# A change to a kernel

A Trainium2 kernel in Tile for eight cores. Each change is traced through the code before it is run; then its result is given, and at the end why.

## The inputs

From the reference program:

~~~python
kernel_name = 'mk_seq_preln_d1_jaxref_r4_4f9719'
~~~

The reference program's inputs, by name, type and shape, before any split over the cores:

~~~text
L0_attn_x: bfloat16 [8, 512, 256]
L0_attn_Wq: bfloat16 [256, 256]
L0_attn_bq: bfloat16 [256]
L0_attn_Wk: bfloat16 [256, 256]
L0_attn_bk: bfloat16 [256]
L0_attn_Wv: bfloat16 [256, 256]
L0_attn_bv: bfloat16 [256]
L0_attn_Wo: bfloat16 [256, 256]
L0_attn_bo: bfloat16 [256]
L0_ffn_gate_w: bfloat16 [16, 256]
L0_ffn_Wg: bfloat16 [16, 1024, 256]
L0_ffn_Wu: bfloat16 [16, 1024, 256]
L0_ffn_Wd: bfloat16 [16, 256, 1024]
L0_ffn_Sg: bfloat16 [512, 256]
L0_ffn_Su: bfloat16 [512, 256]
L0_ffn_Sd: bfloat16 [256, 512]
~~~

## The kernel

This version passes the check below.

~~~python
import numpy as np
import ml_dtypes
from concourse import mybir
import concourse.bass as bass
AF = mybir.ActivationFunctionType
ALU = mybir.AluOpType
AX = mybir.AxisListType
BF = mybir.dt.bfloat16
F32 = mybir.dt.float32
I32 = mybir.dt.int32
ALL = ("core_a", "core_b", "hbm")
RG = [list(range(8))]
NEG = -1.0e30
ROW = 144
T_SEARCH = 16
PASSES = 4
def input_shard_spec():
    return {
        "L0_attn_x": (ALL, None, None),
        "L0_ffn_Wg": (ALL, None, None),
        "L0_ffn_Wu": (ALL, None, None),
        "L0_ffn_Wd": (ALL, None, None),
    }
def _const_tables():
    p = np.arange(128)[:, None]
    cols, off = {"A": [], "B": [], "C": []}, {}
    def put(tb, name, a):
        off[name] = (tb, sum(c.shape[1] for c in cols[tb]), a.shape[1])
        cols[tb].append(a.astype(np.float32))
    put("A", "ident", (p == np.arange(128)[None]).astype(np.float32))
    put("A", "bm", (p // 16 == np.arange(8)[None]).astype(np.float32))
    put("A", "bm4", ((p % 64) // 16 == np.arange(4)[None]).astype(np.float32))
    put("A", "e0", np.repeat((p == 0), 16, 1).astype(np.float32))
    put("A", "ones", np.ones((128, 128)))
    c = np.arange(130)[None]
    r = p % 64
    band = np.where(c < 65, (c == 0) | (c - 1 >= r), (c == 65) | (c - 66 <= r))
    for name in ("mid", "0", "3"):
        hs = []
        for half in range(2):
            ok = band
            if name == "0":
                ok = ok & ~((c == 0) & ((half == 0) | (r == 0)))
                if half == 0:
                    ok = ok & ~((c > 0) & (c < 65))
            if name == "3" and half == 1:
                ok = ok & ~(c > 65)
            hs.append(np.where(ok, 0, NEG))
        put("B", "ms_" + name, np.concatenate(hs, 1))
    vb = np.zeros((128, 272))
    for i in range(16):
        vb[i, i * 17:(i + 1) * 17] = 1
    put("B", "vbm", vb)
    put("C", "tri", (p < np.arange(128)[None]).astype(np.float32))
    put("C", "pcol", p.astype(np.float32))
    put("C", "iv", np.repeat(np.arange(32), 32)[None].repeat(128, 0))
    put("C", "iu", np.repeat(np.arange(16), 32)[None].repeat(128, 0))
    put("C", "jj", np.arange(32)[None].repeat(128, 0))
    return {k: np.concatenate(v, 1).astype(ml_dtypes.bfloat16) for k, v in cols.items()}, off
def kernel(tc, ins, outs):
    nc = tc.nc
    V, S, G, PE = nc.vector, nc.scalar, nc.gpsimd, nc.tensor
    ET = mybir.EngineType
    x_in = ins["L0_attn_x"]
    out = outs[0]
    tabs, off = _const_tables()
    ctab = {k: nc.inline_tensor(v, name="ctab" + k) for k, v in tabs.items()}
    fio = np.zeros((128, 2 * T_SEARCH), np.float32)
    fio[:] = np.tile(np.arange(T_SEARCH), 2)[None]
    ftab = nc.inline_tensor(fio, name="ftab")
    em = np.zeros((8, 128, 2, 16), np.float32)
    for c in range(8):
        for e in range(2):
            em[c, :, e, 2 * c + e] = 1.0
    etab = nc.inline_tensor(em.reshape(8, 128, 32), name="etab")
    pid = nc.sync.partition_id()
    from contextlib import ExitStack
    with ExitStack() as st:
        sb = st.enter_context(tc.tile_pool(name="sb", bufs=1))
        wk = st.enter_context(tc.tile_pool(name="wk", bufs=2))
        ps = st.enter_context(tc.tile_pool(name="ps", bufs=1, space=bass.MemoryType.PSUM))
        dr = st.enter_context(tc.tile_pool(name="dr", bufs=1, space=bass.MemoryType.DRAM))
        def T(shape, dt, name):
            return sb.tile(shape, dt, name=name)
        def psS(dt=F32):
            return ps.tile([128, 512 if dt == F32 else 1024], dt, name="psS", tag="S", bufs=5)
        def psX(dt=F32):
            return ps.tile([128, 512 if dt == F32 else 1024], dt, name="psX", tag="mx", bufs=2)
        def psO(dt=F32):
            return ps.tile([128, 512 if dt == F32 else 1024], dt, name="psO", tag="O", bufs=1)
        def psM(dt=F32):
            flip[0] ^= 1
            return psX(dt) if flip[0] else psO(dt)
        flip = [0]
        S.preload_act_table_set("natural_log_exp_and_others")
        xt = T([128, 4, 256], BF, "xt")
        W = {n: T([128, 2, 256], BF, n) for n in ("Wq", "Wk", "Wv", "Wo")}
        cts = {k: T([128, v.shape[1]], BF, "ct" + k) for k, v in tabs.items()}
        bqc = T([128, 2], BF, "bqc")
        brow = T([1, 2, 256], BF, "brow")
        gw = T([16, 256], BF, "gw")
        ft = T([128, 2 * T_SEARCH], F32, "ft")
        emask = T([128, 2, 16], F32, "emask")
        def ldw(eng, n):
            eng.dma_start(out=W[n][:], in_=ins["L0_attn_" + n].rearrange("(k p) d -> p k d", p=128))
        nc.sync.dma_start(out=xt[:], in_=x_in[0].rearrange("(t p) d -> p t d", p=128))
        S.dma_start(out=cts["A"][:], in_=ctab["A"][:])
        ldw(nc.sync, "Wk")
        ldw(S, "Wq")
        nc.sync.dma_start(out=bqc[:], in_=ins["L0_attn_bq"][:].rearrange("(g p) -> p g", p=128))
        ldw(nc.sync, "Wv")
        S.dma_start(out=cts["B"][:], in_=ctab["B"][:])
        for i, n in enumerate(("bv", "bo")):
            nc.sync.dma_start(out=brow[:, i, :], in_=ins["L0_attn_" + n][:].unsqueeze(0))
        ldw(nc.sync, "Wo")
        nc.sync.dma_start(out=gw[:], in_=ins["L0_ffn_gate_w"][:])
        nc.sync.dma_start(out=ft[:], in_=ftab[:])
        nc.sync.dma_start(out=emask[:].rearrange("p a b -> p (a b)"), in_=etab[bass.ds(pid, 1)].rearrange("o p c -> (o p) c"))
        def C(name, rows=128):
            tb, o, n = off[name]
            return cts[tb][0:rows, o:o + n]
        ident, ones = C("ident"), C("ones")
        iof = ft[:, 0:2 * T_SEARCH]
        SgT = T([128, 2, 512], BF, "SgT")
        SuT = T([128, 2, 512], BF, "SuT")
        SdT = T([128, 4, 256], BF, "SdT")
        WgT = [T([128, 2, 1024], BF, f"WgT{e}") for e in range(2)]
        WuT = [T([128, 2, 1024], BF, f"WuT{e}") for e in range(2)]
        WdT = [T([128, 8, 256], BF, f"WdT{e}") for e in range(2)]
        ctr = [dr.tile([8, 4, 128, 256], BF, name=f"ctr{e}") for e in range(2)]
        ctr_flat = [c[:].rearrange("r t p d -> (r t p d)").rearrange("(a p f) -> a p f", p=128, f=2048) for c in ctr]
        zz = T([128, 2048], BF, "zz")
        late = [(SgT, ins["L0_ffn_Sg"][:]), (SuT, ins["L0_ffn_Su"][:]), (SdT, ins["L0_ffn_Sd"][:])]
        for e in range(2):
            late += [(WgT[e], ins["L0_ffn_Wg"][e]), (WuT[e], ins["L0_ffn_Wu"][e]), (WdT[e], ins["L0_ffn_Wd"][e])]
        def late_dma(n):
            for _ in range(n):
                if late:
                    a, b = late.pop(0)
                    nc.sync.dma_start_transpose(out=a[:], in_=b)
        def late_zero(a):
            nc.sync.dma_start(out=ctr_flat[a // 4][a % 4], in_=zz[:])
        KT = T([128, 2, 512], BF, "KT")
        KM = T([128, 2, 4, 640], BF, "KM")
        eps = T([128, 1], F32, "eps")
        Q016 = T([128, 48], BF, "Q016")
        Va = T([128, 4, 272], BF, "Va")
        Vs = T([128, 5, 272], BF, "Vs")
        VR = T([128, 2, 4, 16, 17], BF, "VR")
        cb = T([128, 6], F32, "cb")
        V.memset(eps[:], 1e-5)
        G.tensor_copy(cb[:, 2:6], C("bm4"))
        G.tensor_scalar(cb[:, 0:2], bqc[:], 0.25, None, op0=ALU.mult)
        G.memset(KM[:, :, :, 0:64], 0.0); G.memset(KM[:, :, :, 576:640], 0.0)
        G.memset(Q016[:], 0.0)
        G.memset(VR[:], 0.0)
        G.memset(zz[:], 0.0)
        G.memset(Va[:].rearrange("p t (h d) -> p t h d", d=17)[:, :, :, 16:17], 1.0)
        G.memset(Vs[0:64, 0, :], 0.0); G.memset(Vs[64:128, 4, :], 0.0)
        man = st.enter_context(ExitStack())
        man.enter_context(tc.manual_schedule(engines={ET.PE, ET.Activation, ET.DVE, ET.SP}))
        late_dma(6)
        wz = T([128, 512], BF, "wz")
        V.memset(wz[:], 0.0)
        pw_ = psX()
        for _ in range(12):
            PE.matmul(pw_[:], lhsT=wz[:, 0:128], rhs=wz[:], start=True, stop=True)
        def layernorm_stats(src, mv, t, pfx):
            s6 = wk.tile([128, 6], F32, name=pfx + "s6")
            V.bn_stats(s6[:], src)
            V.bn_aggr(mv[:, t, :], s6[:])
        def rstd_of(mv, rstd, sl):
            l = wk.tile([128, 4], F32, name="lnv")
            S.activation(l[:, sl], mv[:, sl, 1], AF.Ln, bias=eps[:])
            S.activation(rstd[:, sl], l[:, sl], AF.Exp, scale=-0.5)
        mv1, rs1 = T([128, 4, 2], F32, "mv1"), T([128, 4], F32, "rs1")
        xn = T([128, 4, 256], BF, "xn")
        for t in range(4):
            layernorm_stats(xt[:, t, :], mv1, t, "a")
            rstd_of(mv1, rs1, slice(t, t + 1))
        for t in range(4):
            V.tensor_scalar(xn[:, t, :], xt[:, t, :], mv1[:, t, 0:1], rs1[:, t:t + 1], op0=ALU.subtract, op1=ALU.mult)
        xnT = T([128, 2, 512], BF, "xnT")
        pt = psM(BF)
        for t in range(4):
            for k in range(2):
                PE.transpose(pt[:, k * 512 + t * 128:k * 512 + t * 128 + 128], xn[:, t, k * 128:(k + 1) * 128], ident)
        V.tensor_copy(xnT[:].rearrange("p k t -> p (k t)"), pt[:])
        QT = T([128, 2, 512], BF, "QT")
        orow = C("ones", 1)
        def qk(g):
            pq = [psS(), psS()]
            for which, n in enumerate(("Wk", "Wq")):
                for k in range(2):
                    PE.matmul(pq[which][:], lhsT=W[n][:, k, g * 128:(g + 1) * 128], rhs=xnT[:, k, :], start=(k == 0), stop=(k == 1))
            S.activation(KT[:, g, :], pq[0][:], AF.Copy)
            S.activation(QT[:, g, :], pq[1][:], AF.Identity, scale=0.25, bias=cb[:, g:g + 1])
        def kmask(g, r0):
            for r in range(r0, r0 + 2):
                V.tensor_scalar(KM[:, g, r, 64:576], KT[:, g, :], cb[:, 2 + r:3 + r], None, op0=ALU.mult)
        va4, vs4 = Va[:].rearrange("p t (h d) -> p t h d", d=17), Vs[:].rearrange("p t (h d) -> p t h d", d=17)
        def vproj(tp):
            pv = psS().rearrange("p (i c) -> p i c", c=256)
            for ti in range(2):
                t = 2 * tp + ti
                for k in range(2):
                    PE.matmul(pv[:, ti, :], lhsT=xnT[:, k, t * 128:(t + 1) * 128], rhs=W["Wv"][:, k, :], start=(k == 0), stop=False)
                PE.matmul(pv[:, ti, :], lhsT=orow, rhs=brow[:, 0, :], start=False, stop=True)
            S.activation(va4[:, 2 * tp:2 * tp + 2, :, 0:16], pv.rearrange("p t (h d) -> p t h d", d=16), AF.Copy)
        def vshift():
            nc.sync.dma_start(out=Vs[0:64, 1:5, :], in_=Va[64:128, 0:4, :])
            nc.sync.dma_start(out=Vs[64:128, 0:4, :], in_=Va[0:64, 0:4, :])
            G.tensor_copy(VR[0:64, 1, 0:3, 0::2], va4[0:64, 1:4, 0::2])
            G.tensor_copy(VR[64:128, 0, 1:4, 1::2], va4[64:128, 0:3, 1::2])
            G.tensor_copy(VR[0:64, 0, :, 0::2], vs4[0:64, 1:5, 0::2])
            G.tensor_copy(VR[64:128, 1, :, 1::2], vs4[64:128, 0:4, 1::2])
        bm = C("bm")
        V0 = T([16, 272], BF, "V0")
        m0, l0, rl0 = T([16, 1], F32, "m0"), T([16, 1], F32, "l0"), T([16, 1], F32, "rl0")
        P0 = T([16, 512], BF, "P0")
        P0T = T([128, 64], BF, "P0T")
        T0 = T([16, 272], BF, "T0")
        row0 = T([1, 272], BF, "row0")
        gwT = T([128, 2, 16], BF, "gwT")
        sgw = T([128, 16], F32, "sgw")
        def pre_v0():
            pv0 = psX()
            PE.matmul(pv0[0:16, 0:272], lhsT=C("e0"), rhs=Va[:, 0], start=True, stop=True)
            V.tensor_tensor(V0[:], pv0[0:16, 0:272], C("vbm", 16), op=ALU.mult)
        def pre_a():
            V.tensor_tensor(Q016[:].rearrange("p (g x) -> p g x", x=24)[:, :, 0:8], QT[:, :, 0:1].to_broadcast([128, 2, 8]), bm.unsqueeze(1).to_broadcast([128, 2, 8]), op=ALU.mult)
        def pre_b():
            p = psX()
            for g in range(2):
                PE.matmul(p[0:16, :], lhsT=Q016[:, g * 16:(g + 1) * 16], rhs=KT[:, g, :], start=(g == 0), stop=(g == 1))
            V.tensor_reduce(m0[:], p[0:16, :], axis=AX.X, op=ALU.max, negate=True)
            S.activation(P0[:], p[0:16, :], AF.Exp, bias=m0[:], accum_out=l0[:])
            V.reciprocal(rl0[:], l0[:])
        def pre_c():
            p = psX(BF)
            for kb in range(4):
                PE.transpose(p[:, kb * 16:(kb + 1) * 16], P0[:, kb * 128:(kb + 1) * 128], ident[0:16, 0:16])
            V.tensor_copy(P0T[:], p[:, 0:64])
        def pre_d():
            p = psX()
            for kb in range(4):
                PE.matmul(p[0:16, 0:272], lhsT=P0T[:, kb * 16:(kb + 1) * 16], rhs=Va[:, kb], start=(kb == 0), stop=(kb == 3))
            V.scalar_tensor_tensor(T0[:], p[0:16, 0:272], rl0[:], C("vbm", 16), op0=ALU.mult, op1=ALU.mult)
        def pre_e():
            p = psX()
            PE.matmul(p[0:1, 0:272], lhsT=ones[0:16, 0:1], rhs=T0[:], start=True, stop=True)
            V.tensor_copy(row0[:], p[0:1, 0:272])
        def pre_gw():
            pgw = psX(BF)
            for k in range(2):
                PE.transpose(pgw[:, 16 * k:16 * k + 16], gw[:, k * 128:(k + 1) * 128], ident[0:16, 0:16])
            V.tensor_copy(gwT[:].rearrange("p k e -> p (k e)"), pgw[:, 0:32])
        def pre_sgw():
            p = psX()
            for k in range(2):
                PE.matmul(p[:, 0:16], lhsT=ones, rhs=gwT[:, k, :], start=(k == 0), stop=(k == 1))
            V.tensor_copy(sgw[:], p[:, 0:16])
        Sp, nms, sgs, ls, PTs, Os, pgTs = {}, {}, {}, {}, {}, {}, {}
        def s_chunk(c):
            b, q4 = c // 4, c % 4
            G8, j0 = q4 // 2, 2 * (q4 % 2)
            if q4 == 0:
                nms[b] = wk.tile([128, 16], F32, name="nm")
                sgs[b] = wk.tile([128, 16], F32, name="sg")
            mk = C("ms_0" if b == 0 else ("ms_3" if b == 3 else "ms_mid")).rearrange("p (h a c) -> p h a c", h=2, c=65)
            p = [psS(), psS()]
            Sp[c] = p
            for hf in range(2):
                for i in range(2):
                    PE.matmul(p[i][64 * hf:64 * hf + 64, :].rearrange("p (j a c) -> p j a c", j=2, c=128)[:, :, :, 0:65],
                              lhsT=ident[64 * i:64 * i + 64, 64 * i:64 * i + 64], rhs=mk[64 * i:64 * i + 64, hf].unsqueeze(1).to_broadcast([64, 2, 2, 65]),
                              start=True, stop=False, skip_group_check=True, tile_position=(64 * i, 64 * hf))
            for j in range(2):
                for hf in range(2):
                    for i in range(2):
                        k0 = 128 * b + 64 * hf
                        PE.matmul(p[i][64 * hf:64 * hf + 64, j * 256 + 1:j * 256 + 193],
                                  lhsT=QT[64 * i:64 * i + 64, G8, k0:k0 + 64], rhs=KM[64 * i:64 * i + 64, G8, j0 + j, k0:k0 + 192],
                                  start=False, stop=True, skip_group_check=True, tile_position=(64 * i, 64 * hf))
            for i in range(2):
                PE.matmul(p[i][:, 0:512:256], lhsT=QT[64 * i:64 * i + 64, G8, 128 * b:128 * b + 128], rhs=KM[64 * i:64 * i + 64, G8, j0:j0 + 2, 64],
                          start=False, stop=True, skip_group_check=True, tile_position=(64 * i, 0))
            nm, sg = [t[b][:, 8 * G8:8 * G8 + 8].rearrange("p (i x) -> p i x", x=4)[:, :, j0:j0 + 2] for t in (nms, sgs)]
            for i in range(2):
                V.tensor_reduce(nm[:, i], p[i][:].rearrange("p (j c) -> p j c", c=256)[:, :, 0:193], axis=AX.X, op=ALU.max, negate=True)
                V.tensor_tensor(sg[:, i], p[i][:, 0:512:256], nm[:, i], op=ALU.add)
        def e_chunk(c):
            b, q4 = c // 4, c % 4
            P = wk.tile([128, 768], BF, name="P", bufs=3)
            for rr in range(4):
                i, j = rr // 2, rr % 2
                h = 8 * (q4 // 2) + 2 * (q4 % 2) + 4 * i + j
                S.activation(P[:, rr * 192:(rr + 1) * 192], Sp[c][i][:, j * 256 + 1:j * 256 + 193], AF.Exp, bias=nms[b][:, h:h + 1])
            PT = wk.tile([128, 6, 128], BF, name="PT", bufs=4)
            PTs[c] = PT
            if c < 14:
                nc.sync.dma_start_transpose(out=PT[:], in_=P[:])
            else:
                Pl[c] = P
            if q4 == 3:
                pgb = wk.tile([128, 16], BF, name="pgb")
                S.activation(pgb[:], sgs[b][:], AF.Exp)
                pgTs[b] = pgb
        def p_tr(c):
            p = [psS(BF), psS(BF)]
            for i in range(6):
                PE.transpose(p[i // 3][:, (i % 3) * 128:(i % 3 + 1) * 128], Pl[c][:, i * 128:(i + 1) * 128], ident)
            V.tensor_copy(PTs[c][:, 0:3, :].rearrange("p a q -> p (a q)"), p[0][:, 0:384])
            if c == 14:
                V.tensor_copy(PTs[c][:, 3:6, :].rearrange("p a q -> p (a q)"), p[1][:, 0:384])
            else:
                S.activation(PTs[c][:, 3:6, :].rearrange("p a q -> p (a q)"), p[1][:, 0:384], AF.Copy)
        Pl = {}
        def pg_fin(b):
            p = psX(BF)
            PE.transpose(p[0:16, 0:128], pgTs[b][:], ident)
            t = wk.tile([16, 128], BF, name="pgT")
            V.tensor_copy(t[:], p[0:16, 0:128])
            pgTs[b] = t
        def pv_chunk(c):
            b, q4 = c // 4, c % 4
            PT = PTs[c]
            if q4 == 0:
                Os[b] = psO()
            O = Os[b]
            for pr in range(2):
                he = 8 * (q4 // 2) + 2 * (q4 % 2) + 4 * pr
                ho = he + 1
                ce, co = slice(he * 17, he * 17 + 17), slice(ho * 17, ho * 17 + 17)
                for hf in range(2):
                    vt = Vs[:, b] if hf == 0 else Va[:, b]
                    PE.matmul(O[64 * hf:64 * hf + 64, ce], lhsT=PT[:, 3 * pr, 64 * hf:64 * hf + 64], rhs=vt[:, ce], start=(q4 == 0 and pr == 0), stop=True, skip_group_check=True, tile_position=(0, 64 * hf))
                for hf in range(2):
                    vt = Va[:, b] if hf == 0 else Vs[:, b + 1]
                    PE.matmul(O[64 * hf:64 * hf + 64, co], lhsT=PT[:, 3 * pr + 2, 64 * hf:64 * hf + 64], rhs=vt[:, co], start=False, stop=True, skip_group_check=True, tile_position=(0, 64 * hf))
                for hf in range(2):
                    PE.matmul(O[64 * hf:64 * hf + 64, he * 17:he * 17 + 34], lhsT=PT[:, 3 * pr + 1, 64 * hf:64 * hf + 64], rhs=VR[:, hf, b, he:he + 2].rearrange("p h d -> p (h d)"), start=False, stop=True, skip_group_check=True, tile_position=(0, 64 * hf))
            if q4 == 3:
                PE.matmul(O[:, 0:272], lhsT=pgTs[b][:], rhs=V0[:], start=False, stop=True, skip_group_check=True)
        x1 = T([128, 4, 256], F32, "x1")
        mv2, rs2 = T([128, 4, 2], F32, "mv2"), T([128, 4], F32, "rs2")
        xr = T([128, 4, ROW], F32, "xr")
        xn2T = T([128, 2, 512], BF, "xn2T")
        sc = T([128, 4, 16], F32, "sc")
        scs = T([128, 8, 4, 2], F32, "scs")
        ons, ots, los = {}, {}, {}
        def tail0(b):
            On = wk.tile([128, 256], BF, name="On")
            O3 = Os[b][:, 0:272].rearrange("p (h d) -> p h d", d=17)
            rec = wk.tile([128, 16, 1], F32, name="rec")
            V.reciprocal(rec[:], O3[:, :, 16:17])
            V.tensor_tensor(On[:].rearrange("p (h d) -> p h d", d=16), O3[:, :, 0:16], rec[:].to_broadcast([128, 16, 16]), op=ALU.mult)
            if b == 0:
                V.tensor_copy(On[0:1, :].rearrange("p (h d) -> p h d", d=16), row0[:].rearrange("p (h d) -> p h d", d=17)[:, :, 0:16])
            ons[b] = On
        def tail1(b):
            pT = psX(BF)
            for k in range(2):
                PE.transpose(pT[:, k * 128:(k + 1) * 128], ons[b][:, k * 128:(k + 1) * 128], ident)
            OT = wk.tile([128, 2, 128], BF, name="OT")
            cp(b, OT[:].rearrange("p k q -> p (k q)"), pT[:, 0:256])
            ots[b] = OT
        def cp(b, o, i):
            if b < 2:
                V.tensor_copy(o, i)
            else:
                S.activation(o, i, AF.Copy)
        def tail2(b):
            pw = psX()
            PE.matmul(pw[:, 0:256], lhsT=orow, rhs=brow[:, 1, :], start=True, stop=False)
            for k in range(2):
                PE.matmul(pw[:, 0:256], lhsT=ots[b][:, k, :], rhs=W["Wo"][:, k, :], start=False, stop=(k == 1))
            V.tensor_tensor(x1[:, b, :], xt[:, b, :], pw[:, 0:256], op=ALU.add)
            xhi = wk.tile([128, 256], BF, name="xhi")
            xlo = wk.tile([128, 256], BF, name="xlo")
            (S.activation(xhi[:], x1[:, b, :], AF.Copy) if b >= 2 else G.tensor_copy(xhi[:], x1[:, b, :]))
            s6 = wk.tile([128, 6], F32, name="bs6")
            V.bn_stats(s6[:], x1[:, b, :])
            E = V if b >= 2 else G
            E.tensor_tensor(xlo[:], x1[:, b, :], xhi[:], op=ALU.subtract)
            V.bn_aggr(mv2[:, b, :], s6[:])
            rstd_of(mv2, rs2, slice(b, b + 1))
            los[b] = (xhi, xlo)
        def tail3(b):
            px = psX(BF)
            for i, t in enumerate(los[b]):
                for k in range(2):
                    PE.transpose(px[:, 256 * i + k * 128:256 * i + (k + 1) * 128], t[:, k * 128:(k + 1) * 128], ident)
            xT = wk.tile([128, 2, 2, 128], BF, name="xT")
            V.tensor_copy(xT[:].rearrange("p a k q -> p (a k q)"), px[:, 0:512])
            los[b] = xT
        def tail4(b):
            pl = psX()
            for a in range(2):
                for k in range(2):
                    PE.matmul(pl[:, 0:16], lhsT=los[b][:, a, k, :], rhs=gwT[:, k, :], start=(a == 0 and k == 0), stop=(a == 1 and k == 1))
            u = wk.tile([128, 16], F32, name="u")
            V.scalar_tensor_tensor(u[:], sgw[:], mv2[:, b, 0:1], pl[:, 0:16], op0=ALU.mult, op1=ALU.subtract)
            lm, nr = wk.tile([128, 1], F32, name="lm"), wk.tile([128, 1], F32, name="nr")
            V.tensor_scalar(nr[:], rs2[:, b:b + 1], -1.0, None, op0=ALU.mult)
            V.tensor_reduce(lm[:], u[:], axis=AX.X, op=ALU.min)
            V.tensor_tensor(lm[:], lm[:], rs2[:, b:b + 1], op=ALU.mult)
            ex = wk.tile([128, 16], F32, name="ex")
            es = wk.tile([128, 1], F32, name="es")
            S.activation(ex[:], u[:], AF.Exp, bias=lm[:], scale=nr[:], accum_out=es[:])
            er = wk.tile([128, 1], F32, name="er")
            V.reciprocal(er[:], es[:])
            V.tensor_scalar(scs[:, :, b, :], ex[:].rearrange("p (s e) -> p s e", e=2), er[:], None, op0=ALU.mult)
            G.tensor_scalar(xr[:, b, 128:144], ex[:], er[:], None, op0=ALU.mult)
        def tail5(b):
            E = V if b >= 2 else G
            E.tensor_scalar(xr[:, b, 0:128].bitcast(BF), x1[:, b, :], mv2[:, b, 0:1], rs2[:, b:b + 1], op0=ALU.subtract, op1=ALU.mult)
        def tail6(b):
            px = psX(BF)
            for k in range(2):
                PE.transpose(px[:, k * 128:(k + 1) * 128], xr[:, b, k * 64:(k + 1) * 64].bitcast(BF), ident)
            cp(b, xn2T[:, :, 128 * b:128 * b + 128], px[:, 0:256].rearrange("p (k q) -> p k q", q=128))
        PVL = 4
        sched = {}
        def at(step, f, *a):
            sched.setdefault(step, []).append((f, a))
        at(0, kmask, 0, 2)
        at(0, qk, 1)
        at(1, kmask, 1, 0)
        at(1, vproj, 0)
        at(1, vproj, 1)
        at(1, vshift)
        at(1, kmask, 1, 2)
        for i, f in enumerate((pre_a, pre_v0, pre_b, pre_c, pre_d, pre_e, pre_gw, pre_sgw)):
            at(max(2, i + 1), f)
        for i in range(3):
            at(4 + 3 * i, late_dma, 1)
        tl = (tail0, tail1, tail2, tail3, tail4, tail5, tail6)
        for b in range(3):
            at(4 * b + 6, pg_fin, b)
            for i, f in enumerate(tl):
                at(4 * b + 3 + PVL + i + (i > 3 and b == 0), f, b)
        drain = [(e_chunk, 15), (tail5, 1), (tail1, 2), (tail6, 1), (p_tr, 14), (pv_chunk, 12), (tail2, 2), (p_tr, 15), (pv_chunk, 13), (tail3, 2), (pv_chunk, 14), (pg_fin, 3),
                 (tail4, 2), (pv_chunk, 15), (tail0, 3), (tail1, 3), (tail2, 3), (tail5, 2), (tail3, 3), (tail4, 3), (tail6, 2), (tail5, 3), (tail6, 3)]
        qk(0)
        kmask(0, 0)
        for s in range(16):
            todo = [x for x in sched.get(s, []) if not (x[0].__name__.startswith("tail") and x[1][0] == 2 and x[0] is not tail0)]
            old = [x for x in todo if x[0] in (tail4, tail5, tail6)]
            new_ = [x for x in todo if x[0] in (tail0, tail1, tail2, tail3)]
            for f, a in old:
                f(*a)
            s_chunk(s)
            if 0 <= s - 1:
                e_chunk(s - 1)
            for f, a in todo:
                if (f, a) not in old and (f, a) not in new_:
                    f(*a)
            if 0 <= s - PVL:
                pv_chunk(s - PVL)
            for f, a in new_:
                f(*a)
        for f, a in drain:
            f(a)
        nc.sync.dma_start(out=cts["C"][:], in_=ctab["C"][:])
        for i in range(8):
            late_zero(i)
        def xchg(o, i, sems_kind, pat, **kw):
            with tc.collective(replica_groups=RG, shared_outs=[o], sems=1) as cc:
                (recv,) = cc.sems
                inc = cc.remote_dma_broadcast_einops(o, i, remote_sem=recv, **{sems_kind: pat}, **kw)
                cc.wait_inc(recv, inc, acquire=[o])
        scr = T([128, 8, 8], F32, "scr")
        xchg(scr[:], scs[:].rearrange("p s t e -> p s (t e)"), "rearrange", "R p S k -> S p R k")
        xg = dr.tile([8, 4, 128, ROW], F32, name="xg")
        xchg(xg[:], xr[:], "repeat", "R p t d -> S R t p d")
        base = T([128, 4, 256], F32, "base")
        hs = T([128, 4, 512], BF, "hs")
        gas, uss = {}, {}
        def sh_g(m):
            p = psS()
            for k in range(2):
                PE.matmul(p[:], lhsT=SgT[:, k, m * 128:(m + 1) * 128], rhs=xn2T[:, k, :], start=(k == 0), stop=(k == 1))
            gas[m] = wk.tile([128, 512], BF, name="gas")
            S.activation(gas[m][:], p[:], AF.Gelu)
        def sh_u(m):
            p = psS()
            for k in range(2):
                PE.matmul(p[:], lhsT=SuT[:, k, m * 128:(m + 1) * 128], rhs=xn2T[:, k, :], start=(k == 0), stop=(k == 1))
            u_ = wk.tile([128, 512], BF, name="uss")
            S.activation(u_[:], p[:], AF.Copy)
            G.tensor_tensor(hs[:, m, :], gas[m][:], u_[:], op=ALU.mult)
        def sh_dn():
            for t in range(4):
                p = psM()
                for m in range(4):
                    PE.matmul(p[:, 0:256], lhsT=hs[:, m, t * 128:(t + 1) * 128], rhs=SdT[:, m, :], start=(m == 0), stop=(m == 3))
                V.tensor_tensor(base[:, t, :], x1[:, t, :], p[:, 0:256], op=ALU.add)
        sh_g(0)
        sh_u(0)
        sh_plan = [[(sh_g, 1)], [(sh_u, 1)], [(sh_g, 2)], [(sh_u, 2)]]
        s2 = T([128, 2, 32], F32, "s2")
        V.tensor_copy(s2[:].rearrange("p e (r t) -> p e r t", t=4), scr[:].rearrange("p r (t e) -> p e r t", e=2))
        pcf = T([128, 1], F32, "pcf")
        V.tensor_copy(pcf[:], C("pcol"))
        Ts = T_SEARCH
        thr = wk.tile([128, 2, Ts], F32, name="thr")
        V.tensor_scalar(thr[:], iof.rearrange("p (e k) -> p e k", e=2), 1.0 / Ts, None, op0=ALU.mult)
        lo = T([128, 2, 1], F32, "lo")
        for ps_i in range(PASSES):
            pc = psM()
            for hh in range(2):
                cmp = wk.tile([128, 16, 2, Ts], BF, name="cmp")
                V.tensor_tensor(cmp[:], s2[:, :, 16 * hh:16 * hh + 16].rearrange("p e j -> p j e").unsqueeze(3).to_broadcast([128, 16, 2, Ts]), thr[:].unsqueeze(1).to_broadcast([128, 16, 2, Ts]), op=ALU.is_ge)
                for j in range(16):
                    PE.matmul(pc[:, 0:2 * Ts], lhsT=ones, rhs=cmp[:, j].rearrange("p e k -> p (e k)"), start=(hh == 0 and j == 0), stop=(hh == 1 and j == 15))
            for f, m in sh_plan[ps_i]:
                f(m)
            ge = wk.tile([128, 2, Ts], F32, name="ge")
            V.scalar_tensor_tensor(ge[:], pc[:, 0:2 * Ts].rearrange("p (e k) -> p e k", e=2), 512.0, thr[:], op0=ALU.is_ge, op1=ALU.mult)
            V.tensor_reduce(lo[:].rearrange("p e o -> p (e o)"), ge[:], axis=AX.X, op=ALU.max)
            if ps_i < PASSES - 1:
                thr = wk.tile([128, 2, Ts], F32, name="thr")
                V.scalar_tensor_tensor(thr[:], iof.rearrange("p (e k) -> p e k", e=2), float(Ts) ** -(ps_i + 2), lo[:].to_broadcast([128, 2, Ts]), op0=ALU.mult, op1=ALU.add)
        mk = T([128, 2, 32], BF, "mk")
        V.tensor_tensor(mk[:], s2[:], lo[:].to_broadcast([128, 2, 32]), op=ALU.is_ge)
        pp = psM()
        mkf = mk[:].rearrange("p e j -> p (e j)")
        PE.matmul(pp[:, 64:128], lhsT=ones, rhs=mkf, start=True, stop=True, skip_group_check=True)
        PE.matmul(pp[:, 0:64], lhsT=C("tri"), rhs=mkf, start=True, stop=True, skip_group_check=True)
        sh_g(3)
        sh_u(3)
        big = T([128, 64], F32, "big")
        V.tensor_scalar(big[:], mkf, -4096.0, 4096.0, op0=ALU.mult, op1=ALU.add)
        cnt = T([128, 2, 32], F32, "cnt")
        V.tensor_copy(cnt[:].rearrange("p e j -> p (e j)"), pp[:, 64:128])
        inc = T([128, 2, 32], F32, "inc")
        for e in range(2):
            V.tensor_tensor_scan(inc[:, e, :], cnt[:, e, :], cnt[:, e, :], 0.0, op0=ALU.add, op1=ALU.bypass)
        V.tensor_tensor(big[:], big[:], pp[:, 0:64], op=ALU.add)
        V.tensor_tensor(inc[:], inc[:], cnt[:], op=ALU.subtract)
        posi = T([128, 64], I32, "posi")
        V.tensor_tensor(posi[:], inc[:].rearrange("p e j -> p (e j)"), big[:], op=ALU.add)
        vi, ui = T([128, 64], I32, "vi"), T([128, 64], I32, "ui")
        V.tensor_scalar(vi[:], posi[:], 31, None, op0=ALU.bitwise_and)
        V.tensor_scalar(ui[:], posi[:], 5, None, op0=ALU.logical_shift_right)
        vb, ub = T([128, 2, 32], BF, "vb"), T([128, 2, 32], BF, "ub")
        V.tensor_copy(vb[:].rearrange("p e j -> p (e j)"), vi[:])
        V.tensor_copy(ub[:].rearrange("p e j -> p (e j)"), ui[:])
        idx = [T([128, 4], I32, f"idx{e}") for e in range(2)]
        xgf = xg[:].rearrange("r t p d -> (r t p) d")
        ctf = [c[:].rearrange("r t p d -> (r t p) d") for c in ctr]
        xe = [T([128, 4, ROW], F32, f"xe{e}") for e in range(2)]
        for e in range(2):
            V1 = T([128, 32, 32], BF, f"V1{e}")
            V.tensor_tensor(V1[:], vb[:, e].unsqueeze(1).to_broadcast([128, 32, 32]), C("iv").rearrange("p (v j) -> p v j", j=32), op=ALU.is_equal)
            U1 = T([128, 2, 16, 32], BF, f"U1{e}")
            V.tensor_tensor(U1[:, 0], ub[:, e].unsqueeze(1).to_broadcast([128, 16, 32]), C("iu").rearrange("p (v j) -> p v j", j=32), op=ALU.is_equal)
            V.tensor_tensor(U1[:, 1], U1[:, 0], C("jj").unsqueeze(1).to_broadcast([128, 16, 32]), op=ALU.mult)
            V.tensor_scalar(U1[:, 0], U1[:, 0], pcf[:], None, op0=ALU.mult)
            pid_ps = psM()
            for j in range(32):
                PE.matmul(pid_ps[0:32, 0:32], lhsT=V1[:, :, j], rhs=U1[:, :, :, j].rearrange("p w u -> p (w u)"), start=(j == 0), stop=(j == 31))
            idxf = T([32, 16], F32, f"idxf{e}")
            V.tensor_copy(idxf[:], pid_ps[0:32, 0:16])
            V.scalar_tensor_tensor(idxf[:], pid_ps[0:32, 16:32], 128.0, idxf[:], op0=ALU.mult, op1=ALU.add)
            for q in range(4):
                V.tensor_copy(idx[e][32 * q:32 * q + 32, :], idxf[:, q::4])
            for h in range(4):
                G.indirect_dma_start(out=xe[e][:, h, :], out_offset=None, in_=xgf, in_offset=bass.IndirectOffsetOnAxis(ap=idx[e][:, h:h + 1], axis=0))
        sh_dn()
        ws, hTs = {}, {}
        scat = {}
        def gu(e, a):
            if a == 0:
                hTs[e] = T([128, 8, 512], BF, f"hT{e}")
                ws[e] = T([128, 4], F32, f"w{e}")
            xeT = wk.tile([128, 2, 256], BF, name="xeT")
            pt = psM(BF)
            for h in range(2):
                for k in range(2):
                    PE.transpose(pt[:, k * 256 + h * 128:k * 256 + h * 128 + 128], xe[e][:, 2 * a + h, k * 64:(k + 1) * 64].bitcast(BF), ident)
            V.tensor_copy(xeT[:].rearrange("p k t -> p (k t)"), pt[:, 0:512])
            wsl = wk.tile([128, 2, 16], F32, name="wsl")
            V.tensor_tensor(wsl[:], xe[e][:, 2 * a:2 * a + 2, 128:144], emask[:, e:e + 1, :].to_broadcast([128, 2, 16]), op=ALU.mult)
            V.tensor_reduce(ws[e][:, 2 * a:2 * a + 2], wsl[:], axis=AX.X, op=ALU.add)
            for m in range(8):
                p = psS()
                for i, w_ in enumerate((WgT[e], WuT[e])):
                    for k in range(2):
                        PE.matmul(p[:, i * 256:(i + 1) * 256], lhsT=w_[:, k, m * 128:(m + 1) * 128], rhs=xeT[:, k, :], start=(k == 0), stop=(k == 1))
                ga = wk.tile([128, 256], BF, name="ga", bufs=3)
                S.activation(ga[:], p[:, 0:256], AF.Gelu)
                V.tensor_tensor(hTs[e][:, m, a * 256:(a + 1) * 256], ga[:], p[:, 256:512], op=ALU.mult)
        def dn(e, a):
            for h in (2 * a, 2 * a + 1):
                p = psM()
                for m in range(8):
                    PE.matmul(p[:, 0:256], lhsT=hTs[e][:, m, h * 128:(h + 1) * 128], rhs=WdT[e][:, m, :], start=(m == 0), stop=(m == 7))
                eo = wk.tile([128, 256], BF, name="eo", bufs=4)
                V.tensor_scalar(eo[:], p[:, 0:256], ws[e][:, h:h + 1], None, op0=ALU.mult)
                d = G.indirect_dma_start(out=ctf[e], out_offset=bass.IndirectOffsetOnAxis(ap=idx[e][:, h:h + 1], axis=0), in_=eo[:], in_offset=None)
                for o in scat.setdefault(e, []):
                    tc.declare_no_dep(d.ins, o, reason="the slots of one expert hold different tokens")
                scat[e].append(d.ins)
        cr = [T([128, 8, 4, 256], BF, f"cr{e}") for e in range(2)]
        fin = T([128, 4, 256], BF, "fin")
        fo = T([128, 8, 4, 256], BF, "fo")
        gu(0, 0)
        gu(0, 1)
        dn(0, 0)
        dn(0, 1)
        gu(1, 0)
        xchg(cr[0][:], ctr[0][:], "rearrange", "R S t p d -> S p R t d")
        gu(1, 1)
        dn(1, 0)
        dn(1, 1)
        acc = [psS(), psS()]
        def add(e, t):
            for r in range(8):
                PE.matmul(acc[t // 2][:, (t % 2) * 256:(t % 2) * 256 + 256], lhsT=ident, rhs=cr[e][:, r, t, :], start=(e == 0 and r == 0 and t % 2 == 0), stop=True, skip_group_check=True)
        for t in range(4):
            add(0, t)
        outv = out[:].rearrange("b (t p) d -> p b t d", p=128)
        with tc.collective(replica_groups=RG, shared_outs=[cr[1][:]], sems=4) as cc:
            incs = [cc.remote_dma_broadcast_einops(cr[1][:, :, t, :], ctr[1][:, t], remote_sem=cc.sems[t], rearrange="R S p d -> S p R d") for t in range(4)]
            for t in range(4):
                cc.wait_inc(cc.sems[t], incs[t], acquire=[cr[1][:, :, t, :]])
        for t in range(4):
            add(1, t)
            V.tensor_tensor(fin[:, t, :], base[:, t, :], acc[t // 2][:, (t % 2) * 256:(t % 2) * 256 + 256], op=ALU.add)
        with tc.collective(replica_groups=RG, shared_outs=[fo[:]], sems=4) as cc:
            incs = [cc.remote_dma_broadcast_einops(fo[:, :, t, :], fin[:, t, :], remote_sem=cc.sems[t], repeat="R p d -> S p R d") for t in range(4)]
            for t in range(4):
                cc.wait_inc(cc.sems[t], incs[t], acquire=[fo[:, :, t, :]])
        for t in range(4):
            nc.sync.dma_start(out=outv[:, :, t, :], in_=fo[:, :, t, :])
        man.close()
~~~

## The check

Each version is built for the chip and then run in the instruction-level simulator with its race detector on. The run must end, and the outputs must be finite and agree with the reference within bounds. A version can fail by a data race, a semaphore race, a deadlock, NaN or inf, wrong values, a read of memory that it has not written, or a refusal by the build. The simulator fills memory that was never written with NaN and refuses most reads of bytes that still belong to an earlier tile. Tile gives a tile its slot at its first write; tiles of one tag take their slots in the order in which the code first writes them, while other ready work may be reordered; a deadlock over slots is found when the kernel is built.

## Change 1, to the kernel above

~~~diff
--- before.py
+++ after.py
@@ -98,6 +98,7 @@
         cts = {k: T([128, v.shape[1]], BF, "ct" + k) for k, v in tabs.items()}
         bqc = T([128, 2], BF, "bqc")
         brow = T([1, 2, 256], BF, "brow")
+        boc = T([128, 2], BF, "boc")
         gw = T([16, 256], BF, "gw")
         ft = T([128, 2 * T_SEARCH], F32, "ft")
         emask = T([128, 2, 16], F32, "emask")
@@ -114,6 +115,7 @@
             nc.sync.dma_start(out=brow[:, i, :], in_=ins["L0_attn_" + n][:].unsqueeze(0))
         ldw(nc.sync, "Wo")
         nc.sync.dma_start(out=gw[:], in_=ins["L0_ffn_gate_w"][:])
+        nc.sync.dma_start(out=boc[:], in_=ins["L0_attn_bo"][:].rearrange("(g p) -> p g", p=128))
         nc.sync.dma_start(out=ft[:], in_=ftab[:])
         nc.sync.dma_start(out=emask[:].rearrange("p a b -> p (a b)"), in_=etab[bass.ds(pid, 1)].rearrange("o p c -> (o p) c"))
         def C(name, rows=128):
@@ -197,7 +199,7 @@
             S.activation(QT[:, g, :], pq[1][:], AF.Identity, scale=0.25, bias=cb[:, g:g + 1])
         def kmask(g, r0):
             for r in range(r0, r0 + 2):
-                V.tensor_scalar(KM[:, g, r, 64:576], KT[:, g, :], cb[:, 2 + r:3 + r], None, op0=ALU.mult)
+                (G if (g, r0) == (1, 2) else V).tensor_scalar(KM[:, g, r, 64:576], KT[:, g, :], cb[:, 2 + r:3 + r], None, op0=ALU.mult)
         va4, vs4 = Va[:].rearrange("p t (h d) -> p t h d", d=17), Vs[:].rearrange("p t (h d) -> p t h d", d=17)
         def vproj(tp):
             pv = psS().rearrange("p (i c) -> p i c", c=256)
@@ -260,6 +262,28 @@
             for k in range(2):
                 PE.matmul(p[:, 0:16], lhsT=ones, rhs=gwT[:, k, :], start=(k == 0), stop=(k == 1))
             V.tensor_copy(sgw[:], p[:, 0:16])
+        WoT = T([128, 2, 256], BF, "WoT")
+        WG = T([128, 2, 2, 16], BF, "WG")
+        xtT = T([128, 4, 2, 128], BF, "xtT")
+        def pre_wot():
+            p = psX(BF)
+            for dk in range(2):
+                for k in range(2):
+                    PE.transpose(p[:, dk * 256 + k * 128:dk * 256 + (k + 1) * 128], W["Wo"][:, k, dk * 128:(dk + 1) * 128], ident)
+            S.activation(WoT[:].rearrange("p a b -> p (a b)"), p[:, 0:512], AF.Copy)
+        def pre_wg():
+            p = psX()
+            for k in range(2):
+                for dk in range(2):
+                    PE.matmul(p[:, 16 * k:16 * k + 16], lhsT=WoT[:, dk, k * 128:(k + 1) * 128], rhs=gwT[:, dk, :], start=(dk == 0), stop=(dk == 1))
+            pk = p[:, 0:32].rearrange("p (k e) -> p k e", e=16)
+            V.tensor_copy(WG[:, 0], pk)
+            V.tensor_tensor(WG[:, 1], pk, WG[:, 0], op=ALU.subtract)
+        def pre_xt(b):
+            p = psX(BF)
+            for k in range(2):
+                PE.transpose(p[:, k * 128:(k + 1) * 128], xt[:, b, k * 128:(k + 1) * 128], ident)
+            S.activation(xtT[:, b].rearrange("p k q -> p (k q)"), p[:, 0:256], AF.Copy)
         Sp, nms, sgs, ls, PTs, Os, pgTs = {}, {}, {}, {}, {}, {}, {}
         def s_chunk(c):
             b, q4 = c // 4, c % 4
@@ -348,7 +372,7 @@
         xn2T = T([128, 2, 512], BF, "xn2T")
         sc = T([128, 4, 16], F32, "sc")
         scs = T([128, 8, 4, 2], F32, "scs")
-        ons, ots, los = {}, {}, {}
+        ons, ots, pls = {}, {}, {}
         def tail0(b):
             On = wk.tile([128, 256], BF, name="On")
             O3 = Os[b][:, 0:272].rearrange("p (h d) -> p h d", d=17)
@@ -363,48 +387,36 @@
             for k in range(2):
                 PE.transpose(pT[:, k * 128:(k + 1) * 128], ons[b][:, k * 128:(k + 1) * 128], ident)
             OT = wk.tile([128, 2, 128], BF, name="OT")
-            cp(b, OT[:].rearrange("p k q -> p (k q)"), pT[:, 0:256])
+            cp(OT[:].rearrange("p k q -> p (k q)"), pT[:, 0:256])
             ots[b] = OT
-        def cp(b, o, i):
-            if b < 2:
-                V.tensor_copy(o, i)
-            else:
-                S.activation(o, i, AF.Copy)
+        def cp(o, i):
+            S.activation(o, i, AF.Copy)
         def tail2(b):
+            pl = psS() if b == 3 else psX()
+            pls[b] = pl
+            for k in range(2):
+                PE.matmul(pl[:, 0:16], lhsT=xtT[:, b, k, :], rhs=gwT[:, k, :], start=(k == 0), stop=False)
+                PE.matmul(pl[:, 0:16], lhsT=boc[:, k:k + 1].to_broadcast([128, 128]), rhs=gwT[:, k, :], start=False, stop=False)
             pw = psX()
-            PE.matmul(pw[:, 0:256], lhsT=orow, rhs=brow[:, 1, :], start=True, stop=False)
+            PE.matmul(pw[:, 0:256], lhsT=ident, rhs=xt[:, b, :], start=True, stop=False)
+            PE.matmul(pw[:, 0:256], lhsT=orow, rhs=brow[:, 1, :], start=False, stop=False)
             for k in range(2):
                 PE.matmul(pw[:, 0:256], lhsT=ots[b][:, k, :], rhs=W["Wo"][:, k, :], start=False, stop=(k == 1))
-            V.tensor_tensor(x1[:, b, :], xt[:, b, :], pw[:, 0:256], op=ALU.add)
-            xhi = wk.tile([128, 256], BF, name="xhi")
-            xlo = wk.tile([128, 256], BF, name="xlo")
-            (S.activation(xhi[:], x1[:, b, :], AF.Copy) if b >= 2 else G.tensor_copy(xhi[:], x1[:, b, :]))
+            for a in range(2):
+                for k in range(2):
+                    PE.matmul(pl[:, 0:16], lhsT=ots[b][:, k, :], rhs=WG[:, a, k, :], start=False, stop=(a == 1 and k == 1))
             s6 = wk.tile([128, 6], F32, name="bs6")
-            V.bn_stats(s6[:], x1[:, b, :])
-            E = V if b >= 2 else G
-            E.tensor_tensor(xlo[:], x1[:, b, :], xhi[:], op=ALU.subtract)
+            V.bn_stats(s6[:], pw[:, 0:256])
             V.bn_aggr(mv2[:, b, :], s6[:])
             rstd_of(mv2, rs2, slice(b, b + 1))
-            los[b] = (xhi, xlo)
-        def tail3(b):
-            px = psX(BF)
-            for i, t in enumerate(los[b]):
-                for k in range(2):
-                    PE.transpose(px[:, 256 * i + k * 128:256 * i + (k + 1) * 128], t[:, k * 128:(k + 1) * 128], ident)
-            xT = wk.tile([128, 2, 2, 128], BF, name="xT")
-            V.tensor_copy(xT[:].rearrange("p a k q -> p (a k q)"), px[:, 0:512])
-            los[b] = xT
+            S.activation(x1[:, b, :], pw[:, 0:256], AF.Copy)
         def tail4(b):
-            pl = psX()
-            for a in range(2):
-                for k in range(2):
-                    PE.matmul(pl[:, 0:16], lhsT=los[b][:, a, k, :], rhs=gwT[:, k, :], start=(a == 0 and k == 0), stop=(a == 1 and k == 1))
             u = wk.tile([128, 16], F32, name="u")
-            V.scalar_tensor_tensor(u[:], sgw[:], mv2[:, b, 0:1], pl[:, 0:16], op0=ALU.mult, op1=ALU.subtract)
+            V.scalar_tensor_tensor(u[:], sgw[:], mv2[:, b, 0:1], pls[b][:, 0:16], op0=ALU.mult, op1=ALU.subtract)
             lm, nr = wk.tile([128, 1], F32, name="lm"), wk.tile([128, 1], F32, name="nr")
-            V.tensor_scalar(nr[:], rs2[:, b:b + 1], -1.0, None, op0=ALU.mult)
             V.tensor_reduce(lm[:], u[:], axis=AX.X, op=ALU.min)
             V.tensor_tensor(lm[:], lm[:], rs2[:, b:b + 1], op=ALU.mult)
+            V.tensor_scalar(nr[:], rs2[:, b:b + 1], -1.0, None, op0=ALU.mult)
             ex = wk.tile([128, 16], F32, name="ex")
             es = wk.tile([128, 1], F32, name="es")
             S.activation(ex[:], u[:], AF.Exp, bias=lm[:], scale=nr[:], accum_out=es[:])
@@ -419,7 +431,7 @@
             px = psX(BF)
             for k in range(2):
                 PE.transpose(px[:, k * 128:(k + 1) * 128], xr[:, b, k * 64:(k + 1) * 64].bitcast(BF), ident)
-            cp(b, xn2T[:, :, 128 * b:128 * b + 128], px[:, 0:256].rearrange("p (k q) -> p k q", q=128))
+            cp(xn2T[:, :, 128 * b:128 * b + 128], px[:, 0:256].rearrange("p (k q) -> p k q", q=128))
         PVL = 4
         sched = {}
         def at(step, f, *a):
@@ -433,21 +445,25 @@
         at(1, kmask, 1, 2)
         for i, f in enumerate((pre_a, pre_v0, pre_b, pre_c, pre_d, pre_e, pre_gw, pre_sgw)):
             at(max(2, i + 1), f)
+        at(7, pre_wot)
+        at(8, pre_wg)
+        for b in range(4):
+            at((5, 6, 9, 10)[b], pre_xt, b)
         for i in range(3):
             at(4 + 3 * i, late_dma, 1)
-        tl = (tail0, tail1, tail2, tail3, tail4, tail5, tail6)
+        tl = (tail0, tail1, tail2, tail4, tail5, tail6)
         for b in range(3):
             at(4 * b + 6, pg_fin, b)
             for i, f in enumerate(tl):
-                at(4 * b + 3 + PVL + i + (i > 3 and b == 0), f, b)
-        drain = [(e_chunk, 15), (tail5, 1), (tail1, 2), (tail6, 1), (p_tr, 14), (pv_chunk, 12), (tail2, 2), (p_tr, 15), (pv_chunk, 13), (tail3, 2), (pv_chunk, 14), (pg_fin, 3),
-                 (tail4, 2), (pv_chunk, 15), (tail0, 3), (tail1, 3), (tail2, 3), (tail5, 2), (tail3, 3), (tail4, 3), (tail6, 2), (tail5, 3), (tail6, 3)]
+                at(4 * b + 3 + PVL + i + (i > 1 and b == 0), f, b)
+        drain = [(e_chunk, 15), (tail1, 2), (p_tr, 14), (pv_chunk, 12), (tail2, 2), (p_tr, 15), (pv_chunk, 13), (tail4, 2), (pv_chunk, 14), (pg_fin, 3),
+                 (pv_chunk, 15), (tail0, 3), (tail1, 3), (tail5, 2), (tail2, 3), (tail6, 2), (tail4, 3), (tail5, 3), (tail6, 3)]
         qk(0)
         kmask(0, 0)
         for s in range(16):
             todo = [x for x in sched.get(s, []) if not (x[0].__name__.startswith("tail") and x[1][0] == 2 and x[0] is not tail0)]
-            old = [x for x in todo if x[0] in (tail4, tail5, tail6)]
-            new_ = [x for x in todo if x[0] in (tail0, tail1, tail2, tail3)]
+            old = [x for x in todo if x[0] in (tail5, tail6)]
+            new_ = [x for x in todo if x[0] in (tail0, tail1, tail2, tail4)]
             for f, a in old:
                 f(*a)
             s_chunk(s)
@@ -471,9 +487,12 @@
                 inc = cc.remote_dma_broadcast_einops(o, i, remote_sem=recv, **{sems_kind: pat}, **kw)
                 cc.wait_inc(recv, inc, acquire=[o])
         scr = T([128, 8, 8], F32, "scr")
-        xchg(scr[:], scs[:].rearrange("p s t e -> p s (t e)"), "rearrange", "R p S k -> S p R k")
         xg = dr.tile([8, 4, 128, ROW], F32, name="xg")
-        xchg(xg[:], xr[:], "repeat", "R p t d -> S R t p d")
+        xc = ExitStack()
+        cc = xc.enter_context(tc.collective(replica_groups=RG, shared_outs=[scr[:], xg[:]], sems=2))
+        inc_s = cc.remote_dma_broadcast_einops(scr[:], scs[:].rearrange("p s t e -> p s (t e)"), remote_sem=cc.sems[0], rearrange="R p S k -> S p R k")
+        inc_x = cc.remote_dma_broadcast_einops(xg[:], xr[:], remote_sem=cc.sems[1], repeat="R p t d -> S R t p d")
+        cc.wait_inc(cc.sems[0], inc_s, acquire=[scr[:]])
         base = T([128, 4, 256], F32, "base")
         hs = T([128, 4, 512], BF, "hs")
         gas, uss = {}, {}
@@ -489,7 +508,7 @@
                 PE.matmul(p[:], lhsT=SuT[:, k, m * 128:(m + 1) * 128], rhs=xn2T[:, k, :], start=(k == 0), stop=(k == 1))
             u_ = wk.tile([128, 512], BF, name="uss")
             S.activation(u_[:], p[:], AF.Copy)
-            G.tensor_tensor(hs[:, m, :], gas[m][:], u_[:], op=ALU.mult)
+            V.tensor_tensor(hs[:, m, :], gas[m][:], u_[:], op=ALU.mult)
         def sh_dn():
             for t in range(4):
                 p = psM()
@@ -548,6 +567,8 @@
         V.tensor_copy(vb[:].rearrange("p e j -> p (e j)"), vi[:])
         V.tensor_copy(ub[:].rearrange("p e j -> p (e j)"), ui[:])
         idx = [T([128, 4], I32, f"idx{e}") for e in range(2)]
+        cc.wait_inc(cc.sems[1], inc_x, acquire=[xg[:]])
+        xc.close()
         xgf = xg[:].rearrange("r t p d -> (r t p) d")
         ctf = [c[:].rearrange("r t p d -> (r t p) d") for c in ctr]
         xe = [T([128, 4, ROW], F32, f"xe{e}") for e in range(2)]
~~~

### Trace

1. Inventory, in diff order.
 - `boc` [128,2] BF is added, with one SP DMA from `L0_attn_bo`.
 - `kmask(1, 2)` moves to GpSimd and writes `KM[:, 1, 2:4, 64:576]`.
 - `WoT`, `WG`, `xtT` and `pre_wot`, `pre_wg`, `pre_xt` are added, the PSUM tiles of the three functions all on tag `mx`.
 - `los` becomes `pls`. `cp` always uses ScalarE.
 - `tail2` builds the gate logits in `pl` (tag `mx`, or `S` for b = 3) and the residual sum in `pw`. `tail3` is removed. `tail4` reads `pls[b]`.
 - `tl` shrinks from 7 to 6 entries, the offset test becomes `i > 1`, and `drain`, `old` and `new_` are rewritten.
 - The two `xchg` calls become one open collective with `sems=2`. The wait for `xg` moves to after `idx` is declared.
 - `sh_u` multiplies on VectorE.

2. `boc`: the rearrange `"(g p) -> p g"` of 256 values gives [128,2], the same form as `bqc`. The reader is `lhsT=boc[:, k:k + 1].to_broadcast([128, 128])`, a stationary operand with step 0, SBUF bf16, 128 columns. With rhs `gwT[:, k, :]` it sums bo·gw over the 128 rows for every token. That is the bias part of the logits. Row order k·128+p matches `gwT`, which comes from `gw[:, k * 128:(k + 1) * 128]`.

3. GpSimd `kmask(1, 2)`: KT, KM and cb all lie in SBUF, so no PSUM operand reaches GpSimd. The readers are the chunks with G8 = 1 and j0 = 2, first c = 3. Tile tracks the write-to-read dependency on `KM`.

4. New `pre_` functions. `pre_wot` fills p columns dk·256 + k·128 with the transpose of `Wo[:, k, dk block]`, so `WoT[:, dk, k*128:...]` holds [d, row k]. `pre_wg` takes lhsT = that block and rhs `gwT[:, dk]`, giving (Wo·gw)[row k, e]. The bank holds two groups, k = 0 then k = 1. The second start clears bits after the first group is complete, and the Trainium skill's PSUM page states that the data stays. `V.tensor_tensor(WG[:, 1], pk, WG[:, 0], ...)` has one PSUM input only, within the same page's limit. Order: `pre_gw` sits at step 7, `pre_wot` at 7, `pre_wg` at 8. `pre_xt` sits at 5, 6, 9, 10. All precede their `tail2` calls.

5. Does `pl` hold an `mx` slot too long? Steps come from `4 * b + 3 + PVL + i + (i > 1 and b == 0)`.
 - b = 0: tail0 7, tail1 8, tail2 10, tail4 11, tail5 12, tail6 13.
 - b = 1: tail0 11, tail1 12, tail2 13, tail4 14, tail5 15, tail6 16.
 - At step 10, `pg_fin(1)` and `pre_xt(3)` run before tail2(0), which then takes both slots (`pl`, `pw`). Step 11 takes no `mx` tile before tail4(0).
 - At step 13 tail2(1) takes both slots. At step 14 `pg_fin(2)` runs before tail4(1) and needs one. `pw` is free after `V.bn_stats` and `S.activation(x1...)`, both issued in step 13. Slots come from a free pool, so `pg_fin(2)` takes the `pw` slot without needing `pl`.
 - In the drain, tail4(2) precedes `pg_fin(3)`. tail2(3) puts `pl` in tag `S`, leaving `mx` for `pw` and then tail6(2).
 No cycle shows over slots.

6. Is the arithmetic of tail2 sound? `pl` starts with x·gw at k = 0, adds bo·gw, then the attention part against `WG[:, 0]` and `WG[:, 1]`; only the first matmul has start=True. `pw` lies in another bank and starts once with identity times xt. Since ident is symmetric, it gives xt in fp32. `bn_stats` of `pw` on VectorE and the copy to `x1` on ScalarE read one bank from two engines; Tile serializes any same-bank pair of two engines within a tile. `tail4` forms u = sgw·mean − logits as before, with one PSUM input.

7. Does every tail call still happen once per block? The loop is `for s in range(16)`, so steps 0 to 15 run. From step 5, b = 1 has tail6 at 4 + 3 + 4 + 5 = 16. `sched[16]` is never fetched. The old drain covered this with `(tail5, 1)` and `(tail6, 1)`, which lay at 16 and 17 under the old seven-entry `tl`. The new drain reads `(e_chunk, 15), (tail1, 2), (p_tr, 14), (pv_chunk, 12), (tail2, 2), (p_tr, 15), (pv_chunk, 13), (tail4, 2), (pv_chunk, 14), (pg_fin, 3), (pv_chunk, 15), (tail0, 3), (tail1, 3), (tail5, 2), (tail2, 3), (tail6, 2), (tail4, 3), (tail5, 3), (tail6, 3)`. tail5(1) is now at step 15 and runs in `old`, so its absence is right. `(tail6, 1)` appears neither there nor in any executed step.

8. Other blocks: tail6(0) runs at step 13, tail6(2) and tail6(3) in the drain. For b = 2, tail0 is at 15 and passes the filter; the rest are in the drain. Only block 1's tail6 is lost.

9. What does tail6(1) write? `cp(xn2T[:, :, 128 * b:128 * b + 128], ...)` with b = 1 writes `xn2T[:, :, 128:256]`. The other three calls write 0:128, 256:384 and 384:512. `xn2T = T([128, 2, 512], BF, "xn2T")` lies in the `bufs=1` pool with no memset, and no other printed line writes it.

10. Who reads those columns? `sh_g(0)` issues `PE.matmul(p[:], lhsT=SgT[...], rhs=xn2T[:, k, :], ...)`, over all 512 columns. So columns 128 to 255 are read unwritten on every schedule. They are NaN-filled, and would travel through Gelu, `hs`, `sh_dn`, `base` to `fin`. The first event is the read itself.

11. Collective: `scr` is waited on `cc.sems[0]` before `s2` is formed, and `xg` on `cc.sems[1]` before the indirect gathers. Each semaphore has one broadcast, so counts cannot mix. Whether builder rules restrict ordinary instructions between opening and `xc.close()` is not shown; no printed line refuses it.

12. `sh_u` on VectorE: `gas[m]`, `u_` and `hs` are all in SBUF, legal. New SBUF is 4 + 1024 + 128 + 2048 bytes per partition for `boc`, `WoT`, `WG` and `xtT`, while `xhi`, `xlo` and `xT` go away. Growth is small.

13. Weighing: the slot order and the open collective show no failure in the printed lines. The lost `tail6(1)` is certain and independent of timing. It should be met at `sh_g(0)`, where the matmul reads `xn2T[:, :, 128:256]`, never written. The forecast is a failure by an uninitialised read. NaN in the outputs would be only its consequence, and a build refusal over the open collective is the lesser alternative.

Verdict before the run: it reads memory that it has not written, or goes out of bounds (chance of passing: 3 in 100).

### Result

The version read memory that it had not written, or went out of bounds.

~~~text
concourse.bass_interp.WorkerFailure: Worker process crashed during simulation: 1 (exit code 1), 2 (exit code 1), 3 (exit code 1), 4 (exit code 1), 5 (exit code 1), 6 (exit code 1), 7 (exit code 1), 8 (exit code 1)
Worker 1 raised RuntimeError: Attempt to read data for sbuf tensor xn2T_250 (id: 69) accessed memory that's partially uninitialized
(The other workers' errors are in this exception's `raised`, and on stderr.)
~~~

## Trying a fix

Steps 7 to 10 of the trace already found this fault. The message's `xn2T_250` is `xn2T`, and its "partially uninitialized" part is columns 128 to 255, which only the missing `tail6(1)` writes. The repair has to run that call after `tail5(1)` and before `sh_g(0)`; the drain is the place.

~~~diff
--- before.py
+++ after.py
@@ -457,5 +457,5 @@
             for i, f in enumerate(tl):
                 at(4 * b + 3 + PVL + i + (i > 1 and b == 0), f, b)
-        drain = [(e_chunk, 15), (tail1, 2), (p_tr, 14), (pv_chunk, 12), (tail2, 2), (p_tr, 15), (pv_chunk, 13), (tail4, 2), (pv_chunk, 14), (pg_fin, 3),
+        drain = [(e_chunk, 15), (tail1, 2), (tail6, 1), (p_tr, 14), (pv_chunk, 12), (tail2, 2), (p_tr, 15), (pv_chunk, 13), (tail4, 2), (pv_chunk, 14), (pg_fin, 3),
                  (pv_chunk, 15), (tail0, 3), (tail1, 3), (tail5, 2), (tail2, 3), (tail6, 2), (tail4, 3), (tail5, 3), (tail6, 3)]
         qk(0)
~~~

`tail6(1)` now fills the missing 128 columns from `xr[:, 1]`, which `tail5(1)` wrote at step 15. Its `mx` tile is released by its own ScalarE copy, and no `pl` is held there, since `tail4(1)` ran at step 14, so two slots suffice. No new tile name or SBUF is added. What remains is a fault after `sh_g(0)`: the open collective's later `xg` wait, or the routing under the new logit arithmetic. Both look sound, so passing is likely. Chance of passing: 86 in 100.

The patched version passed the check.

The patch cures the fault: with `(tail6, 1)` back in `drain` the whole check passes, so no second fault lay behind it in the simulator. The patched version was not run on a chip. It gives up no part of the change and adds only the dependencies that the missing copy needs. Any later place in `drain`, as long as it stays ahead of `sh_g(0)`, would likely serve as well; that was not tried.

## Why change 1 failed

The rule is the check's own: memory that was never written may as a rule not be read as a matmul's operand. Before the change, the entry `(tail6, 1)` in the old `drain` protected these columns, because that list ran after the loop whatever step the schedule gave.

A chip would be harmed too (not run): the code never writes those columns, so the shared expert of block 1's 128 tokens would be computed from whatever SBUF holds.

The trace in hindsight. Step 7 decided it, by computing step 16 and comparing it with `range(16)` and the new `drain`; steps 9 and 10 led from there to the unwritten columns and their reader. One clause is false, without bearing on the verdict: step 12 ends "Growth is small", but `xhi`, `xlo` and `xT`, with two buffers each, gave back 1024, 1024 and 2048 bytes per partition, more than the 3204 added, so by tile sizes SBUF use shrinks. Step 11 left open whether the builder accepts instructions between opening the collective and `xc.close()`. The patched version keeps those lines, and the slot order of step 5 with one more `mx` tile from `tail6(1)`, so both are settled for the build and simulator, not for a chip.

To carry over. When a change renumbers a step schedule, shortens its stage list or rewrites a hand-made drain list, compute the step of every stage and block, and check that each one the loop does not run, because its step is past the last one or a filter drops it, still stands in the drain ahead of its first reader.
